# A change to a kernel

A Trainium2 kernel in Tile for eight cores. Each change is traced through the code before it is run; then its result is given, and at the end why.

## The inputs

From the reference program:

~~~python
kernel_name = 'mk_adj_resnorm_d2_adj_r2_3d3980'
~~~

The reference program's inputs, by name, type and shape, before any split over the cores:

~~~text
x: bfloat16 [64, 128, 128]
adj: bfloat16 [128, 128]
L0_gnn_W: bfloat16 [128, 384]
L1_gnn_Wg0: bfloat16 [128, 128]
L1_gnn_bg0: bfloat16 [128]
L1_gnn_Wg1: bfloat16 [128, 128]
L1_gnn_bg1: bfloat16 [128]
L1_gnn_Wih: bfloat16 [4, 512, 128]
L1_gnn_Whh: bfloat16 [4, 512, 128]
L1_gnn_bih: bfloat16 [4, 512]
L1_gnn_bhh: bfloat16 [4, 512]
~~~

## The kernel

This version passes the check below.

~~~python
import math
import concourse.bass as bass
from concourse import mybir
from concourse.libnrt import PhysicalAddress, get_dma_mask_from_physical, logical_to_physical_core_id
from concourse.masks import make_identity
BF = mybir.dt.bfloat16
F32 = mybir.dt.float32
ALU = mybir.AluOpType
ACTF = mybir.ActivationFunctionType
AX = mybir.AxisListType
ENG = mybir.EngineType
GATE = [1, 0, 3, 2]
ORDER = """
warm0:P0 warm1:P1 warm3:P2 warm2:P3 adjp:P4 mb:D M001:P5 adjT:A qk0:P6 mbT:D qk1:P7 qkT00:A qkT01:D M002:P0 qkT11:D
M003:P1 M000:P2 qkT10:A S00:P vp1:P3 qk2:P4 max03:D vaug1:A M101:P6 M102:P7 max02:D qkT20:A M100:P1 M103:P3 max00:D
S10:P qkT21:A max01:D M011:P0 M010:P2 max13:D M013:P4 mt0:P5 max11:D M012:P3 S01:P max12:D vp0:P6 mTp0:D max10:D
M111:P7 nm02:P nm03:P vaug0:D M112:P5 exp02:A mt1:P1 nm00:P nm01:P exp03:A mTp1:D M113:P6 M110:P3 exp00:A S11:P
exp01:A nm12:P nm10:P pv0:P1 exp12:A M201:P4 exp10:A M202:P2 rec0:D M203:P0 M200:P5 att0:D S20:P nm13:P y0:D qk3:P3
max21:D exp13:A M213:P1 nm11:P max22:D qkT31:A M212:P4 exp11:A M211:P6 max20:D M300:P2 qkT30:A max23:D pv1:P7 M210:P5
bn0:D M302:P3 mt2:P0 S21:P rec1:D mTp2:D att1:D nm22:P nm21:P ag0:D M303:P0 exp22:A y1:D M301:P7 rstd0:G S30:P exp21:A
bn1:D nm23:P vp2:P4 max30:D nm20:P exp23:A rp:P6 max32:D exp20:A nb0:G M311:P2 vp3:P1 vaug2:A max31:D M312:P3 rsb:A
M310:P5 max33:D pv2:P4 vaug3:A M313:P7 ag1:D rs:A S31:P x1_0:D rstd1:G mt3:P0 rec2:D mTp3:D z0:P1 xd0:S att2:D nm31:P
zT0:A nm30:P nm32:P y2:D exp31:A nb1:G nm33:P u0:P6 x1_1:D exp30:A exp33:A bn2:D z1:P0 xd1:S exp32:A h1_0:A zT1:D
pv3:P4 table:A ag2:D z2_0:P1 x1w00:S u1:P2 rec3:D z2T0:D rstd2:G att3:D u2_0:P5 h1_1:D hT0:A y3:D x1w10:S z2_1:P7
nb2:G x1_2:D X000:P36 z2T1:A bn3:D xd2:S z2:P0 ag3:D u2_1:P1 tg000:A zT2:D rstd3:G sg0000:A hT1:D u2:P4 c000:D
X200:P25 h1_2:A nb3:G x1_3:D th000:A z3:P7 h000:D tg200:A z2_2:P6 x1w21:S zT3:D xd3:S X010:P0 z2T2:A sg2000:A u3:P3
u2_2:P1 sg0100:A h1_3:D X011:P4 hT2:A c200:D tg010:A z2_3:P5 th200:A X400:P76 c010:D z2T3:D th010:A h200:D u2_3:P2
x1w31:S sg4000:A X210:P3 h010:D hT3:D tg400:A H011:P tg210:A X600:P10 sg2100:A c400:D tg011:A th400:A c210:D X211:P5
sg0110:A h400:D sg6000:A pr011:D X410:P7 tg600:A c011:D th210:A X411:P2 c600:D th011:A h210:D tg410:A th600:A h011:D
H211:P sg4100:A X021:P6 h600:D sg2110:A X020:P3 c410:D tg211:A X610:P4 th410:A pr211:D tg020:A X611:P1 sg0200:A h410:D
tg610:A c211:D sg6100:A c020:D H411:P th020:A X022:P0 th211:A c610:D sg4110:A h020:D h211:D H021:P tg411:A th610:A
X220:P7 pr411:D tg021:A X221:P5 sg0210:A h610:D c411:D sg2200:A H611:P pr021:D tg220:A th411:A c220:D tg611:A X222:P3
sg6110:A h411:D c021:D X420:P4 th220:A pr611:D th021:A X421:P2 h220:D tg420:A c611:D sg4200:A H221:P h021:D th611:A
X422:P6 c420:D tg221:A sg2210:A H022:P h611:D th420:A X620:P7 sg0220:A pr221:D h420:D tg022:A c221:D tg620:A H421:P
sg6200:A pr022:D X621:P1 th221:A c022:D tg421:A X622:P4 sg4210:A c620:D h221:D th022:A H222:P th620:A pr421:D h022:D
sg2220:A h620:D c421:D X030:P5 tg222:A H621:P th421:A X031:P0 tg030:A pr222:D sg0300:A h421:D sg6210:A c222:D H422:P
c030:D tg621:A th222:A X032:P7 th030:A pr621:D sg4220:A h222:D h030:D tg422:A c621:D X230:P2 H031:P th621:A pr422:D
yp03:P3 tg230:A sg2300:A h621:D tg031:A c422:D X231:P5 sg0310:A c230:D bn2030:D H622:P th422:A th230:A pr031:D X232:P1
h422:D tg622:A X033:P6 sg6220:A c031:D h230:D X430:P2 bn2032:D th031:A H231:P pr622:D X431:P0 h031:D sg4300:A bn2031:D
tg430:A H032:P tg231:A sg2310:A ag203:D X432:P4 sg0320:A c430:D X233:P2 c622:D tg032:A rstd203:G pr231:D th430:A
pr032:D th622:A h430:D c231:D h622:D H431:P th231:A c032:D X630:P5 tg431:A th032:A h231:D X631:P7 sg4310:A nbf03:G
o032:D H232:P sg6300:A tg630:A X433:P0 h032:D pr431:D c630:D yp43:P5 sg2320:A o031:D tg232:A th630:A H033:P c431:D
o030:A X632:P1 pr232:D h630:D c232:D th431:A bn2430:D tg033:A send03:G th232:A H631:P h431:D sg0330:A bn2432:D H432:P
h232:D tg631:A bn2431:D sg6310:A H233:P pr033:D sg4320:A X633:P3 ag243:D tg432:A tg233:A pr631:D sg2330:A rstd243:G
pr432:D c631:D c033:D pr233:D th631:A c432:D th033:A c233:D th432:A h631:D h033:D th233:A h432:D H632:P h233:D H433:P
o430:D sg6320:A nbf43:G yp01:P6 tg632:A o432:D tg433:A sg4330:A pr632:D bn2010:D o431:A store03:Q c632:D pr433:D
ag201:D th632:A send43:G c433:D rstd201:G h632:D th433:A H633:P h433:D sg6330:A yp41:P7 tg633:A nbf01:G o010:D pr633:D
send01:G bn2410:D c633:D ag241:D th633:A rstd241:G h633:D yp61:P4 nbf41:G o410:D bn2610:D store43:Q send41:G ag261:D
rstd261:G nbf61:G o610:D send61:G store01:Q store41:Q store61:Q
"""
ENGINES = {"P": "PE", "A": "ACT", "D": "DVE", "G": "POOL", "S": "SP", "Q": "Q"}
CLOCK = (1 / 1.2, 1 / 1.95)
TICK, TICK_AT, TICK_COLS = 3413.0, 1600.0, 3060.0
LAT = {"PE": 210, "ACT": 170, "DVE": 140, "POOL": 120, "SP": 2100, "Q": 0}
NBANK = 8
SLACK = 40.0
TWOS = [(0, 2), (2, 2), (4, 2), (6, 2)]
MIX = [(0, 4), (4, 2), (6, 2)]
LAYOUT = ([TWOS] * 4, [(0, 4), (4, 4)], MIX)
STAGGER = 2000.0
WARM = 4
PART = 2
def input_shard_spec():
    return {"x": (("core_a", "core_b", "hbm"), None, None)}
def a_ps(n):
    return n / 1.2 + 51
def a_sb(n):
    return n / 1.2 + 93
def d1(n):
    return (66 + n) / 0.96
def d2(n):
    return (66 + n / 2) / 0.96
class Op:
    def __init__(self, name, alts, fn, deps=(), banks=0, frees=(), after=0.0, tail=0.0):
        self.name, self.alts, self.fn = name, alts, fn
        self.deps = [d for d in deps if d is not None]
        self.banks, self.frees, self.after, self.tail = banks, list(frees), after, tail
        self.users, self.got, self.tiles = [], [], []
        self.cols, self.part, self.wire = 0, 1.0, 0.0
        self.act_deps = []
        for d in self.deps:
            d.users.append(self)
def arrange(ops):
    byname = {o.name: o for o in ops}
    plan = []
    for i, item in enumerate(ORDER.split()):
        name, how = item.split(":")
        o = byname[name]
        o.got = [int(b) for b in how[1:]]
        plan.append((i, ENGINES[how[0]], o))
    assert len(plan) == len(ops)
    return plan
def kernel(tc, ins, outs):
    nc = tc.nc
    P = 128
    AB, NP = 2, 4
    SB = PART
    NS = 8 // SB
    GROUPS, EARLY, LATE = LAYOUT
    x, adj, W = ins["x"], ins["adj"], ins["L0_gnn_W"]
    Wg0, bg0 = ins["L1_gnn_Wg0"], ins["L1_gnn_bg0"]
    Wg1, bg1 = ins["L1_gnn_Wg1"], ins["L1_gnn_bg1"]
    Wih, Whh = ins["L1_gnn_Wih"], ins["L1_gnn_Whh"]
    bih, bhh = ins["L1_gnn_bih"], ins["L1_gnn_bhh"]
    out = outs[0]
    sc = 1.0 / math.sqrt(32.0)
    AP_ = AB * P
    def flat(ap):
        return ap.rearrange("p a b -> p (a b)")
    def over_b(ap, n=AB):
        return ap.unsqueeze(1).to_broadcast([P, n, P])
    with (
        tc.sbuf_pool(name="const", bufs=1) as cp,
        tc.tile_pool(name="dr", bufs=1, space=bass.MemoryType.DRAM) as dp,
        tc.psum_pool(name="ps", bufs=1) as pp,
        tc.manual_schedule(),
    ):
        count = [0]
        def sb(shape, dt=BF, name="t"):
            count[0] += 1
            return cp.tile(shape, dt, name=f"{name}_{count[0]}")
        xt = [sb([P, AB, P], name="x") for i in range(NP)]
        adj_sb, W_sb = sb([P, P], name="adj"), sb([P, 384], name="W")
        wg0, wg1 = sb([P, P], name="wg0"), sb([P, P], name="wg1")
        b0r, b1r = sb([P, P], name="b0r"), sb([P, P], name="b1r")
        bias8 = sb([P, 4, P], name="bias8")
        xT = sb([P, 8, P], name="xT")
        wihT, whhT = sb([P, 4, 4, P], name="wihT"), sb([P, 3, 4, P], name="whhT")
        def load_t(dst, src):
            nc.sync.dma_start_transpose(dst.rearrange("p a b -> p (a b)").unsqueeze(1), src)
        for b in (0, 4):
            load_t(xT[:, b:b + 4], x[b:b + 4].rearrange("b t f -> (b t) f"))
        nc.scalar.dma_start(out=adj_sb[:], in_=adj[:, :])
        ident = sb([P, P], name="ident")
        make_identity(nc, ident[:])
        nc.gpsimd.dma_start(out=W_sb[:], in_=W[:, :])
        one = sb([P, 1], F32, name="one")
        nc.vector.memset(one[:], 1.0)
        warm_src = sb([P, 512], name="warm_src")
        nc.vector.memset(warm_src[:], 0.0)
        junk = sb([P, 1], F32, name="junk")
        nc.scalar.activation(junk[:], one[:], ACTF.Exp)
        for t in (b0r, b1r):
            nc.vector.memset(t[:], 0.0)
        nc.vector.memset(flat(bias8[:]), 0.0)
        onec = sb([P, 1], name="onec")
        nc.vector.memset(onec[:], 1.0)
        mhalf = sb([P, 4], F32, name="mhalf")
        nc.vector.memset(mhalf[:], -0.5)
        rs, rsb = sb([P, P], name="rs"), sb([P, AB, P], name="rsb")
        nc.vector.memset(rs[:], 0.0)
        nc.vector.memset(flat(rsb[:]), 0.0)
        NM = 4 * SB
        mTp = [sb([P, P], name="mTp") for s in range(NS)]
        for t in mTp:
            nc.vector.memset(t[:], 0.0)
        vaug = [sb([P, AB, 4, 33], name="vaug") for i in range(NP)]
        for v in vaug:
            nc.gpsimd.memset(v[:, :, :, 32:33], 1.0)
        msel = sb([P, NM, P], name="msel")
        nc.gpsimd.tensor_scalar(msel[:], ident[:, 0:NM].unsqueeze(2).to_broadcast([P, NM, P]), -1.0, 0.0, ALU.mult, ALU.add)
        e8 = sb([P, 4], name="e8")
        nc.vector.tensor_add(e8[:], ident[:, 0:4], ident[:, 4:8])
        eg = sb([P, 4], name="eg")
        for c in range(4):
            nc.vector.tensor_copy(eg[:, c:c + 1], e8[:, GATE[c]:GATE[c] + 1])
        for i in range(NP):
            nc.gpsimd.dma_start(out=xt[i][:], in_=x[AB * i:AB * i + AB].rearrange("b t f -> t b f"))
        load_t(wihT[:, 0:2].rearrange("p a c r -> p (a c) r"), Wih[0:2].rearrange("a r k -> (a r) k"))
        nc.sync.dma_start(out=b0r[0:1], in_=bg0[:].unsqueeze(0))
        nc.sync.dma_start(out=b1r[0:1], in_=bg1[:].unsqueeze(0))
        nc.sync.dma_start(out=bias8[0:4], in_=bih[:, :].rearrange("p (g h) -> g p h", g=4))
        nc.sync.dma_start(out=bias8[4:8], in_=bhh[:, :].rearrange("p (g h) -> g p h", g=4))
        nc.sync.dma_start(out=wg0[:], in_=Wg0[:, :])
        nc.sync.dma_start(out=wg1[:], in_=Wg1[:, :])
        load_t(whhT[:, 0:2].rearrange("p a c r -> p (a c) r"), Whh[1:3].rearrange("a r k -> (a r) k"))
        load_t(wihT[:, 2:4].rearrange("p a c r -> p (a c) r"), Wih[2:4].rearrange("a r k -> (a r) k"))
        load_t(whhT[:, 2], Whh[3])
        warm = pp.tile([P, 512], F32, name="warm", offset=7 * 2048)
        for _ in range(3):
            nc.tensor.matmul(warm[:], warm_src[:, 0:P], warm_src[:], start=True, stop=True)
        mb, adjT, mbT = sb([P, P], name="mb"), sb([P, P], name="adjT"), sb([P, P], name="mbT")
        qkT = [sb([P, 2, SB, P], name="qkT") for s in range(NS)]
        PT = [sb([P, 4, SB, P], name="PT") for s in range(NS)]
        mx = [sb([P, 4, SB], name="mx") for s in range(NS)]
        x1 = [sb([P, AB, P], name="x1") for i in range(NP)]
        x1w = [sb([P, 4, P], name="x1w") for _ in EARLY]
        hT = sb([P, 8, P], name="hT")
        ops = []
        now = [0.0]
        def op(name, alts, fn, deps=(), **kw):
            cols = alts.pop("cols", 0)
            part = alts.pop("part", 1.0)
            o = Op(name, alts, fn, deps, **kw)
            o.cols, o.part, o.bias = cols, part, now[0]
            ops.append(o)
            return o
        def pe(cols, extra=0, part=1.0):
            return {"PE": extra, "cols": cols, "part": part}
        def psum(o, k=0):
            return o.tiles[k]
        def copy(e, dst, src):
            (nc.scalar.copy if e == "ACT" else nc.vector.tensor_copy)(dst, src)
        def relu(e, dst, src):
            if e == "ACT":
                nc.scalar.activation(dst, src, ACTF.Relu)
            else:
                nc.vector.tensor_relu(dst, src)
        def both(n):
            return {"ACT": a_ps(n), "DVE": d1(n)}
        T0 = 2500.0
        XT = [3200.0, 3200.0, 4400.0, 4400.0]
        o_mb = op("mb", {"DVE": 102}, lambda e: nc.vector.tensor_scalar(mb[:], adj_sb[:], 0.0, -1e30, ALU.is_equal, ALU.mult), after=T0 + 300)
        o_adjp = op("adjp", pe(128), lambda e: nc.tensor.transpose(psum(o_adjp)[:].bitcast(BF)[:, 0:P], adj_sb[:], ident[:]), banks=1, after=T0 + 300)
        o_adjT = op("adjT", both(P), lambda e: copy(e, adjT[:], psum(o_adjp)[:].bitcast(BF)[:, 0:P]), [o_adjp], frees=[(o_adjp, 0)])
        o_mbT = op("mbT", {"DVE": 102}, lambda e: nc.vector.tensor_scalar(mbT[:], adjT[:], 0.0, -1e30, ALU.is_equal, ALU.mult), [o_adjT])
        o_rp = op("rp", pe(128), lambda e: nc.tensor.matmul(psum(o_rp)[0:1, 0:P], onec[:], adjT[:], start=True, stop=True), [o_adjT], banks=1)
        o_rs = op("rs", both(P), lambda e: copy(e, rs[0:1], psum(o_rp)[0:1, 0:P]), [o_rp], frees=[(o_rp, 0)])
        o_rsb = op("rsb", both(AP_), lambda e: copy(e, rsb[0:1], psum(o_rp)[0:1, 0:P].unsqueeze(1).to_broadcast([1, AB, P])), [o_rp], frees=[(o_rp, 0)])
        def project(i):
            s, q = divmod(i * AB, SB)
            def qk(e):
                for k in range(2):
                    nc.tensor.matmul(psum(o_qk)[:, AP_ * k:AP_ * k + AP_], W_sb[:, P * k:P * k + P], flat(xT[:, AB * i:AB * i + AB]), start=(k == 0), stop=(k == 1), skip_group_check=True)
            def vp(e):
                for b in range(AB):
                    nc.tensor.matmul(psum(o_vp)[:, P * b:P * b + P], xT[:, AB * i + b], W_sb[:, 256:384], start=(b == 0), stop=(b == AB - 1), skip_group_check=True)
            o_qk = op(f"qk{i}", pe(2 * AP_), qk, banks=1, after=XT[i])
            o_q = [op(f"qkT{i}{k}", both(AP_), lambda e, k=k: copy(e, qkT[s][:, k, q:q + AB], psum(o_qk)[:, AP_ * k:AP_ * k + AP_].rearrange("p (b t) -> p b t", b=AB)), [o_qk]) for k in range(2)]
            for o in o_q:
                o.frees = [(o_qk, 0)]
            o_vp = op(f"vp{i}", pe(AP_), vp, banks=1, after=XT[i])
            o_v = op(f"vaug{i}", both(AP_), lambda e: copy(e, vaug[i][:, :, :, 0:32], psum(o_vp)[:, 0:AP_].rearrange("p (b h d) -> p b h d", b=AB, h=4)), [o_vp], frees=[(o_vp, 0)])
            return o_q, o_v
        def scores(s, k, deps):
            def masks(e, h):
                nc.tensor.matmul(psum(o_m[h])[:, 0:SB * P], ident[:], over_b((mb if k == 0 else mbT)[:], SB), start=True, stop=False, skip_group_check=True)
            def fn(e):
                for b in range(SB):
                    for h in range(4):
                        r = slice(32 * h, 32 * h + 32)
                        nc.tensor.matmul(psum(o_m[h])[:, P * b:P * b + P], qkT[s][r, k, b], qkT[s][r, 1 - k, b], start=False, stop=(k == 0 and b == SB - 1), skip_group_check=True)
            o_m = []
            for h in range(4):
                o_m.append(op(f"M{s}{k}{h}", pe(SB * P), lambda e, h=h: masks(e, h), deps[:2], banks=1))
            return o_m, op(f"S{s}{k}", pe(SB * P, 220, 0.25), fn, o_m + deps[2:])
        def attend(s, qs, sig_after):
            o_s, o_sq = scores(s, 0, [o_mb, None] + qs)
            maxes = []
            for h in range(4):
                def mxf(e, h=h):
                    nc.vector.reduce_max(mx[s][:, h], psum(o_s[h])[:, 0:SB * P].rearrange("p (b t) -> p b t", b=SB), AX.X)
                maxes.append(op(f"max{s}{h}", {"DVE": d1(SB * P)}, mxf, [o_sq], frees=[(o_s[h], 0)]))
            o_mt = op(f"mt{s}", pe(128), lambda e: nc.tensor.transpose(psum(o_mt)[:].bitcast(BF)[0:NM, 0:P], flat(mx[s][:]), ident[:]), maxes, banks=1)
            o_m = op(f"mTp{s}", {"DVE": 131, "ACT": 158}, lambda e: copy(e, mTp[s][0:NM], psum(o_mt)[:].bitcast(BF)[0:NM, 0:P]), [o_mt], frees=[(o_mt, 0)])
            o_t, o_tq = scores(s, 1, [o_mbT, None] + qs)
            exps = []
            for h in range(4):
                def nm(e, h=h):
                    for b in range(SB):
                        nc.tensor.matmul(psum(o_t[h])[:, P * b:P * b + P], msel[:, SB * h + b], mTp[s][:], start=False, stop=(b == SB - 1), skip_group_check=True)
                o_n = op(f"nm{s}{h}", pe(SB * P), nm, [o_m, o_tq], after=6500.0)
                exps.append(op(f"exp{s}{h}", {"ACT": a_ps(SB * P)}, lambda e, h=h: nc.scalar.activation(flat(PT[s][:, h]), psum(o_t[h])[:, 0:SB * P], ACTF.Exp, scale=sc), [o_n], frees=[(o_t[h], 0)]))
            return exps
        per = SB // AB
        qv, exps = [], []
        for s in range(NS):
            now[0] = STAGGER * per * (NS - s)
            qv += [project(i) for i in range(per * s, per * s + per)]
            exps.append(attend(s, [o for q in qv[per * s:] for o in q[0]], None))
        now[0] = 0.0
        o_table = op("table", {"ACT": 1380}, lambda e: nc.scalar.activation(junk[:], one[:], ACTF.Sigmoid), [o for e in exps for o in e])
        now[0] = -1e6
        for k in range(WARM):
            o_k = op(f"warm{k}", pe(256), None, after=1600.0 + 100 * k, banks=1)
            o_k.fn = lambda e, o_k=o_k: nc.tensor.matmul(psum(o_k)[:, 0:256], warm_src[:, 0:P], warm_src[:, 0:256], start=True, stop=True)
            o_k.frees = [(o_k, 0)]
        now[0] = 0.0
        def body(i):
            now[0] = STAGGER * (NP - i)
            s, q0 = divmod(i * AB, SB)
            def pv(e):
                for b in range(AB):
                    for h in range(4):
                        o = b * 132 + h * 33
                        nc.tensor.matmul(psum(o_pv)[:, o:o + 33], PT[s][:, h, q0 + b], vaug[i][:, b, h], start=(b == 0 and h == 0), stop=(b == AB - 1 and h == 3), skip_group_check=True)
            rec = sb([P, 4 * AB], F32, name="rec")
            att, y = sb([P, AB, 4, 32], name="att"), sb([P, AB, P], name="y")
            st, mv = sb([P, AB, 6], F32, name="st"), sb([P, AB, 2], F32, name="mv")
            ve, rstd = sb([P, AB], F32, name="ve"), sb([P, AB], F32, name="rstd")
            nm_, nbi = sb([P, AB], F32, name="nm"), sb([P, AB], F32, name="nb")
            def pvv():
                return psum(o_pv)[:, 0:AB * 132].rearrange("p (c d) -> p c d", d=33)
            def bn(e):
                for b in range(AB):
                    nc.vector.bn_stats(st[:, b], y[:, b])
            def aggr(e):
                for b in range(AB):
                    nc.vector.bn_aggr(mv[:, b], st[:, b])
            def rst(e):
                nc.gpsimd.tensor_scalar_add(ve[:], mv[:, :, 1], 1e-5)
                nc.gpsimd.tensor_tensor(rstd[:], ve[:], mhalf[:, 0:AB], ALU.pow)
            def nbias(e):
                nc.gpsimd.tensor_scalar(nm_[:], mv[:, :, 0], -1.0, 0.0, ALU.mult, ALU.add)
                nc.gpsimd.tensor_tensor(nbi[:], nm_[:], rstd[:], ALU.mult)
            def apply(e):
                for b in range(AB):
                    if e == "ACT":
                        nc.scalar.activation(x1[i][:, b], y[:, b], ACTF.Identity, scale=rstd[:, b:b + 1], bias=nbi[:, b:b + 1])
                        continue
                    nc.vector.tensor_scalar(x1[i][:, b], y[:, b], mv[:, b, 0:1], rstd[:, b:b + 1], ALU.subtract, ALU.mult)
            o_pv = op(f"pv{i}", {"PE": 230}, pv, exps[s] + [qv[i][1]], banks=1)
            o_rec = op(f"rec{i}", {"DVE": 115}, lambda e: nc.vector.reciprocal(rec[:], pvv()[:, :, 32]), [o_pv])
            o_att = op(f"att{i}", {"DVE": 335}, lambda e: nc.vector.tensor_tensor(att[:].rearrange("p b h d -> p (b h) d"), pvv()[:, :, 0:32], rec[:].unsqueeze(2).to_broadcast([P, 4 * AB, 32]), ALU.mult), [o_rec], frees=[(o_pv, 0)])
            o_y = op(f"y{i}", {"DVE": 202}, lambda e: nc.vector.tensor_tensor(flat(y[:]), att[:].rearrange("p b h d -> p (b h d)"), flat(xt[i][:]), ALU.add), [o_att])
            o_bn = op(f"bn{i}", {"DVE": 404}, bn, [o_y])
            o_ag = op(f"ag{i}", {"DVE": 150}, aggr, [o_bn])
            o_r = op(f"rstd{i}", {"POOL": 950}, rst, [o_ag])
            o_nb = op(f"nb{i}", {"POOL": 450}, nbias, [o_r])
            o_x1 = op(f"x1_{i}", {"DVE": 446, "ACT": 774}, apply, [o_r])
            o_x1.act_deps = [o_nb]
            xd = dp.tile([AB, P, P], BF, name=f"xd{i}")
            o_d = op(f"xd{i}", {"SP": 60}, lambda e: nc.sync.dma_start(out=xd[:].rearrange("b t f -> t b f"), in_=x1[i][:]), [o_x1])
            o_w = []
            for f, (b0, nb) in enumerate(EARLY):
                lo, hi = max(b0, AB * i), min(b0 + nb, AB * i + AB)
                if lo < hi:
                    def wr(e, f=f, b0=b0, lo=lo, hi=hi):
                        nc.sync.dma_start(out=x1w[f][32 * (lo - b0):32 * (hi - b0)], in_=xd[lo - AB * i:hi - AB * i].rearrange("b (k j) f -> (b k) j f", j=4))
                    o_w.append(op(f"x1w{i}{f}", {"SP": 60}, wr, [o_d]))
            def z(e):
                for b in range(AB):
                    nc.tensor.matmul(psum(o_z)[:, P * b:P * b + P], x1[i][:, b], adjT[:], start=(b == 0), stop=(b == AB - 1), skip_group_check=True)
            zT, h1, z2T = sb([P, AB, P], name="zT"), sb([P, AB, P], name="h1"), sb([P, AB, P], name="z2T")
            def u(e):
                nc.tensor.matmul(psum(o_u)[:, 0:AP_], rs[:], over_b(b0r[:]), start=True, stop=False, skip_group_check=True)
                for b in range(AB):
                    nc.tensor.matmul(psum(o_u)[:, P * b:P * b + P], zT[:, b], wg0[:], start=False, stop=(b == AB - 1), skip_group_check=True)
            def z2(e):
                for b in range(AB):
                    nc.tensor.matmul(psum(o_z2)[:, P * b:P * b + P], h1[:, b], adjT[:], start=(b == 0), stop=(b == AB - 1), skip_group_check=True)
            def u2(e):
                nc.tensor.matmul(psum(o_u2)[:, 0:AP_], b1r[:], flat(rsb[:]), start=True, stop=False)
                nc.tensor.matmul(psum(o_u2)[:, 0:AP_], wg1[:], flat(z2T[:]), start=False, stop=True)
            o_z = op(f"z{i}", pe(AP_), z, [o_x1, o_adjT], banks=1)
            o_zT = op(f"zT{i}", both(AP_), lambda e: copy(e, flat(zT[:]), psum(o_z)[:, 0:AP_]), [o_z], frees=[(o_z, 0)])
            o_u = op(f"u{i}", pe(2 * AP_), u, [o_zT, o_rs], banks=1)
            o_h1 = op(f"h1_{i}", both(AP_), lambda e: relu(e, flat(h1[:]), psum(o_u)[:, 0:AP_]), [o_u], frees=[(o_u, 0)])
            o_z2 = op(f"z2_{i}", pe(AP_), z2, [o_h1], banks=1)
            o_z2T = op(f"z2T{i}", both(AP_), lambda e: copy(e, flat(z2T[:]), psum(o_z2)[:, 0:AP_]), [o_z2], frees=[(o_z2, 0)])
            o_u2 = op(f"u2_{i}", pe(2 * AP_), u2, [o_z2T, o_rsb], banks=1)
            o_hT = op(f"hT{i}", both(AP_), lambda e: relu(e, flat(hT[:, AB * i:AB * i + AB]), psum(o_u2)[:, 0:AP_]), [o_u2], frees=[(o_u2, 0)])
            return o_hT, o_w
        bodies = [body(i) for i in range(NP)]
        def cell(g, p, s, xs, shape, hout, h, gc, state, last_write, limit):
            n = math.prod(shape)
            first = h is None
            use = [1, 2, 3] if first else [0, 1, 2, 3]
            per = min(4, 512 // n)
            parts = [use[i:i + per] for i in range(0, len(use), per)]
            nk = len(use)
            def view(t):
                return t.rearrange("p (b n) -> p b n", b=shape[0]) if len(shape) == 2 else t
            def xpart(e):
                for j, gs in enumerate(parts):
                    ps = psum(o_xp, j)
                    k = len(gs)
                    nc.tensor.matmul(ps[:, 0:k * n].rearrange("p (a n) -> p a n", n=n), bias8[:, p], eg[:, gs[0]:gs[0] + k].unsqueeze(2).to_broadcast([P, k, n]), start=True, stop=False, skip_group_check=True)
                    for a, c in enumerate(gs):
                        nc.tensor.matmul(view(ps[:, a * n:a * n + n]), wihT[:, p, GATE[c]], xs, start=False, stop=(first and a == k - 1), skip_group_check=True)
            def hpart(e):
                for j, gs in enumerate(parts):
                    for a, c in enumerate(gs):
                        nc.tensor.matmul(psum(o_xp, j)[:, a * n:a * n + n], whhT[:, p - 1, GATE[c]], h[1][:], start=False, stop=(a == len(gs) - 1), skip_group_check=True)
            o_xp = op(f"X{g}{p}{s}", pe(2 * nk * n), xpart, [limit] + last_write, banks=len(parts))
            dep = o_xp
            if not first:
                dep = op(f"H{g}{p}{s}", pe(nk * n), hpart, [o_xp, h[0]])
            if first:
                gc = sb([P, 2, n], name="gc")
            sg = sb([P, 3, n], name="sg")
            acts = []
            for j, gs in enumerate(parts):
                sig = [c for c in gs if c < 3]
                if sig:
                    o_a = op(f"sg{g}{p}{s}{j}", {"ACT": a_ps(len(sig) * n)}, lambda e, j=j, sig=sig: nc.scalar.activation(flat(sg[:, sig[0]:sig[-1] + 1]), psum(o_xp, j)[:, 0:len(sig) * n], ACTF.Sigmoid), [dep, o_table], frees=[(o_xp, j)])
                    acts.append(o_a)
                if 3 in gs:
                    q = (len(gs) - 1) * n
                    o_a = op(f"tg{g}{p}{s}", {"ACT": a_ps(n)}, lambda e, j=j, q=q: nc.scalar.activation(gc[:, 1], psum(o_xp, j)[:, q:q + n], ACTF.Tanh), [dep, o_table], frees=[(o_xp, j)])
                    acts.append(o_a)
            o_tg = acts[-1]
            gn = sb([P, 2, n], name="gc")
            if first:
                o_c = op(f"c{g}{p}{s}", {"DVE": d2(n)}, lambda e: nc.vector.tensor_tensor(gn[:, 0], sg[:, 1], gc[:, 1], ALU.mult), acts)
            else:
                pr = sb([P, 2, n], name="pr")
                o_pr = op(f"pr{g}{p}{s}", {"DVE": d2(2 * n)}, lambda e: nc.vector.tensor_tensor(flat(pr[:]), flat(sg[:, 0:2]), flat(gc[:]), ALU.mult), acts + [state])
                o_c = op(f"c{g}{p}{s}", {"DVE": d2(n)}, lambda e: nc.vector.tensor_tensor(gn[:, 0], pr[:, 0], pr[:, 1], ALU.add), [o_pr])
            th = sb([P, n], name="th")
            o_th = op(f"th{g}{p}{s}", {"ACT": a_sb(n)}, lambda e: nc.scalar.activation(th[:], gn[:, 0], ACTF.Tanh), [o_c])
            if hout is None:
                hn = sb([P, n], name="hn")
                o_h = op(f"h{g}{p}{s}", {"DVE": d2(n)}, lambda e: nc.vector.tensor_tensor(hn[:], sg[:, 2], th[:], ALU.mult), [o_th])
            else:
                hn = None
                o_h = op(f"h{g}{p}{s}", {"DVE": d1(n)}, lambda e: nc.vector.tensor_tensor(hout, view(sg[:, 2]), view(th[:]), ALU.mult), [o_th])
            return (o_h, hn), gn, o_c, o_tg
        write = [[bodies[b // AB][0]] for b in range(8)]
        last = []
        def layer(p):
            w = p + 1
            nw = P // w
            made = [None] * 8
            for b0, nb in GROUPS[p]:
                now[0] = STAGGER * (NP - b0 / AB)
                hv = hT[:, b0:b0 + nb]
                deps = [o for b in range(b0, b0 + nb) for o in write[b]]
                deps = list(dict.fromkeys(deps))
                if P % w == 0:
                    fl = hv.rearrange("p b (k j) -> p (b k) j", j=w)
                    cols = [fl[:, :, j] for j in range(w)]
                    shape = [nb * nw]
                else:
                    v = hv[:, :, 0:nw * w].rearrange("p b (k j) -> p b k j", j=w)
                    cols = [v[:, :, :, j] for j in range(w)]
                    shape = [nb, nw]
                h, gc, state = None, None, None
                sigs = [None, None]
                for s in range(w):
                    h, gc, state, sig = cell(b0, p, s, cols[s], shape, cols[s] if s == w - 1 else None, h, gc, state, deps, sigs[-2])
                    sigs.append(sig)
                for b in range(b0, b0 + nb):
                    made[b] = h[0]
            for b in range(8):
                write[b] = [made[b]]
            last.append(made)
        for p in range(4):
            layer(p)
        begun = [False]
        sends = []
        def gather(k, ev, dst):
            sem = cc.sems[k]
            for arm in tc.SwitchCoreId([ENG.Pool, ENG.SP], n=256):
                def phys(rank):
                    return logical_to_physical_core_id(arm.logical - arm.logical % 8 + rank, arm.node_id_4, trn_type="TRN2")
                me, root = arm.logical % 8, phys(0)
                if me:
                    to = PhysicalAddress.from_phys(root)
                    cc.remote_dma(ev[:, me], ev[:, 0], remote_sem=sem, pid=to.pnc, routing_id=to.rid,
                                  dma_engine_mask=get_dma_mask_from_physical(arm.pa.phys, root))
                else:
                    cc.wait_entry_barrier(synchronizes=[ev[:, 1:8]])
                    n = sum(get_dma_mask_from_physical(phys(r), root).bit_count() for r in range(1, 8))
                    cc.wait_inc(sem, n, acquire=[ev[:, 1:8]])
                    nc.sync.dma_start(out=dst, in_=ev[:])
        def finish(b0, nb, j0, nj, layer):
            now[0] = 0.0
            f = [i for i, (a, n) in enumerate(EARLY) if a <= b0 < a + n][0]
            q, rows, kk = 32 * (b0 - EARLY[f][0]), 32 * nb, 32 * EARLY[f][1]
            deps = list(dict.fromkeys(last[layer][b0:b0 + nb]))
            deps += [w for i in range(NP) if AB * i < EARLY[f][0] + EARLY[f][1] and EARLY[f][0] < AB * i + AB for w in bodies[i][1]]
            fl = hT[:, b0:b0 + nb].rearrange("p b (k j) -> p (b k) j", j=4)
            def yp(e):
                ps = psum(o_yp)
                nc.tensor.matmul(ps[0:rows, 0:nj * P], ident[0:kk, q:q + rows], flat(x1w[f][0:kk, j0:j0 + nj]), start=True, stop=False, skip_group_check=True)
                for j in range(nj):
                    nc.tensor.matmul(ps[0:rows, P * j:P * j + P], fl[:, :, j0 + j], ident[:], start=False, stop=(j == nj - 1), skip_group_check=True)
            st, mv = sb([rows, nj, 6], F32, name="st2"), sb([rows, nj, 2], F32, name="mv2")
            ve, rstd = sb([rows, nj], F32, name="ve2"), sb([rows, nj], F32, name="rstd2")
            nm_, nbi = sb([rows, nj], F32, name="nm2"), sb([rows, nj], F32, name="nb2")
            ev = sb([rows, 8, nj * P], name="every")
            k = len(sends)
            sends.append(ev)
            def ag(e):
                for j in range(nj):
                    nc.vector.bn_aggr(mv[:, j], st[:, j])
            def rst(e):
                nc.gpsimd.tensor_scalar_add(ve[:], mv[:, :, 1], 1e-5)
                nc.gpsimd.tensor_tensor(rstd[:], ve[:], mhalf[0:rows, 0:nj], ALU.pow)
            def nbias(e):
                nc.gpsimd.tensor_scalar(nm_[:], mv[:, :, 0], -1.0, 0.0, ALU.mult, ALU.add)
                nc.gpsimd.tensor_tensor(nbi[:], nm_[:], rstd[:], ALU.mult)
            def apply(e, j):
                src = psum(o_yp)[0:rows, P * j:P * j + P]
                if e == "ACT":
                    nc.scalar.activation(ev[:, 0, P * j:P * j + P], src, ACTF.Identity, scale=rstd[:, j:j + 1], bias=nbi[:, j:j + 1])
                else:
                    nc.vector.tensor_scalar(ev[:, 0, P * j:P * j + P], src, mv[:, j, 0:1], rstd[:, j:j + 1], ALU.subtract, ALU.mult)
            o_yp = op(f"yp{b0}{nj}", pe(2 * nj * P, 200 if rows < P else 0), yp, deps, banks=1)
            bns = [op(f"bn2{b0}{nj}{j}", {"DVE": 198}, lambda e, j=j: nc.vector.bn_stats(st[:, j], psum(o_yp)[0:rows, P * j:P * j + P]), [o_yp]) for j in range(nj)]
            o_ag = op(f"ag2{b0}{nj}", {"DVE": 75 * nj}, ag, bns)
            o_r = op(f"rstd2{b0}{nj}", {"POOL": 600 + 200 * nj}, rst, [o_ag])
            o_nb = op(f"nbf{b0}{nj}", {"POOL": 450}, nbias, [o_r])
            aps = [op(f"o{b0}{nj}{j}", {"DVE": 319, "ACT": 344}, lambda e, j=j: apply(e, j), [o_r], frees=[(o_yp, 0)]) for j in range(nj)]
            for o in aps:
                o.act_deps = [o_nb]
            dst = out[:, :, :].rearrange("(r b) (k j) f -> b k r j f", r=8, j=4)[b0:b0 + nb, :, :, j0:j0 + nj].rearrange("b k r j f -> (b k) r (j f)")
            o_s = op(f"send{b0}{nj}", {"POOL": 100}, lambda e: gather(k, ev, dst), aps)
            o_st = op(f"store{b0}{nj}", {"Q": max({3: 2185, 1: 1456}[nj] * rows / P, 1100.0)}, lambda e: None, [o_s], tail=1450.0)
            o_st.wire = 3200.0
        for b0, nb in EARLY:
            finish(b0, nb, 0, 3, 2)
        for b0, nb in LATE:
            finish(b0, nb, 3, 1, 3)
        plan = arrange(ops)
        def emit(part):
            for start, e, o in part:
                o.tiles = [pp.tile([P, 512], F32, name=f"{o.name}_{j}", offset=2048 * b) for j, b in enumerate(o.got)]
                o.fn(e)
        cut = [o.name for _, _, o in plan].index("table")
        emit(plan[:cut])
        with tc.collective(replica_groups=[list(range(8))], shared_outs=[e[:] for e in sends], sems=len(sends)) as cc:
            emit(plan[cut:])
~~~

## The check

Each version is built for the chip and then run in the instruction-level simulator with its race detector on. The run must end, and the outputs must be finite and agree with the reference within bounds. A version can fail by a data race, a semaphore race, a deadlock, NaN or inf, wrong values, a read of memory that it has not written, or a refusal by the build. The simulator fills memory that was never written with NaN and refuses most reads of bytes that still belong to an earlier tile. Tile gives a tile its slot at its first write; tiles of one tag take their slots in the order in which the code first writes them, while other ready work may be reordered; a deadlock over slots is found when the kernel is built.

## Change 1, to the kernel above

~~~diff
--- before.py
+++ after.py
@@ -11,42 +11,41 @@
 ENG = mybir.EngineType
 GATE = [1, 0, 3, 2]
 ORDER = """
-warm0:P0 warm1:P1 warm3:P2 warm2:P3 adjp:P4 mb:D M001:P5 adjT:A qk0:P6 mbT:D qk1:P7 qkT00:A qkT01:D M002:P0 qkT11:D
-M003:P1 M000:P2 qkT10:A S00:P vp1:P3 qk2:P4 max03:D vaug1:A M101:P6 M102:P7 max02:D qkT20:A M100:P1 M103:P3 max00:D
-S10:P qkT21:A max01:D M011:P0 M010:P2 max13:D M013:P4 mt0:P5 max11:D M012:P3 S01:P max12:D vp0:P6 mTp0:D max10:D
-M111:P7 nm02:P nm03:P vaug0:D M112:P5 exp02:A mt1:P1 nm00:P nm01:P exp03:A mTp1:D M113:P6 M110:P3 exp00:A S11:P
-exp01:A nm12:P nm10:P pv0:P1 exp12:A M201:P4 exp10:A M202:P2 rec0:D M203:P0 M200:P5 att0:D S20:P nm13:P y0:D qk3:P3
-max21:D exp13:A M213:P1 nm11:P max22:D qkT31:A M212:P4 exp11:A M211:P6 max20:D M300:P2 qkT30:A max23:D pv1:P7 M210:P5
-bn0:D M302:P3 mt2:P0 S21:P rec1:D mTp2:D att1:D nm22:P nm21:P ag0:D M303:P0 exp22:A y1:D M301:P7 rstd0:G S30:P exp21:A
-bn1:D nm23:P vp2:P4 max30:D nm20:P exp23:A rp:P6 max32:D exp20:A nb0:G M311:P2 vp3:P1 vaug2:A max31:D M312:P3 rsb:A
-M310:P5 max33:D pv2:P4 vaug3:A M313:P7 ag1:D rs:A S31:P x1_0:D rstd1:G mt3:P0 rec2:D mTp3:D z0:P1 xd0:S att2:D nm31:P
-zT0:A nm30:P nm32:P y2:D exp31:A nb1:G nm33:P u0:P6 x1_1:D exp30:A exp33:A bn2:D z1:P0 xd1:S exp32:A h1_0:A zT1:D
-pv3:P4 table:A ag2:D z2_0:P1 x1w00:S u1:P2 rec3:D z2T0:D rstd2:G att3:D u2_0:P5 h1_1:D hT0:A y3:D x1w10:S z2_1:P7
-nb2:G x1_2:D X000:P36 z2T1:A bn3:D xd2:S z2:P0 ag3:D u2_1:P1 tg000:A zT2:D rstd3:G sg0000:A hT1:D u2:P4 c000:D
-X200:P25 h1_2:A nb3:G x1_3:D th000:A z3:P7 h000:D tg200:A z2_2:P6 x1w21:S zT3:D xd3:S X010:P0 z2T2:A sg2000:A u3:P3
-u2_2:P1 sg0100:A h1_3:D X011:P4 hT2:A c200:D tg010:A z2_3:P5 th200:A X400:P76 c010:D z2T3:D th010:A h200:D u2_3:P2
-x1w31:S sg4000:A X210:P3 h010:D hT3:D tg400:A H011:P tg210:A X600:P10 sg2100:A c400:D tg011:A th400:A c210:D X211:P5
-sg0110:A h400:D sg6000:A pr011:D X410:P7 tg600:A c011:D th210:A X411:P2 c600:D th011:A h210:D tg410:A th600:A h011:D
-H211:P sg4100:A X021:P6 h600:D sg2110:A X020:P3 c410:D tg211:A X610:P4 th410:A pr211:D tg020:A X611:P1 sg0200:A h410:D
-tg610:A c211:D sg6100:A c020:D H411:P th020:A X022:P0 th211:A c610:D sg4110:A h020:D h211:D H021:P tg411:A th610:A
-X220:P7 pr411:D tg021:A X221:P5 sg0210:A h610:D c411:D sg2200:A H611:P pr021:D tg220:A th411:A c220:D tg611:A X222:P3
-sg6110:A h411:D c021:D X420:P4 th220:A pr611:D th021:A X421:P2 h220:D tg420:A c611:D sg4200:A H221:P h021:D th611:A
-X422:P6 c420:D tg221:A sg2210:A H022:P h611:D th420:A X620:P7 sg0220:A pr221:D h420:D tg022:A c221:D tg620:A H421:P
-sg6200:A pr022:D X621:P1 th221:A c022:D tg421:A X622:P4 sg4210:A c620:D h221:D th022:A H222:P th620:A pr421:D h022:D
-sg2220:A h620:D c421:D X030:P5 tg222:A H621:P th421:A X031:P0 tg030:A pr222:D sg0300:A h421:D sg6210:A c222:D H422:P
-c030:D tg621:A th222:A X032:P7 th030:A pr621:D sg4220:A h222:D h030:D tg422:A c621:D X230:P2 H031:P th621:A pr422:D
-yp03:P3 tg230:A sg2300:A h621:D tg031:A c422:D X231:P5 sg0310:A c230:D bn2030:D H622:P th422:A th230:A pr031:D X232:P1
-h422:D tg622:A X033:P6 sg6220:A c031:D h230:D X430:P2 bn2032:D th031:A H231:P pr622:D X431:P0 h031:D sg4300:A bn2031:D
-tg430:A H032:P tg231:A sg2310:A ag203:D X432:P4 sg0320:A c430:D X233:P2 c622:D tg032:A rstd203:G pr231:D th430:A
-pr032:D th622:A h430:D c231:D h622:D H431:P th231:A c032:D X630:P5 tg431:A th032:A h231:D X631:P7 sg4310:A nbf03:G
-o032:D H232:P sg6300:A tg630:A X433:P0 h032:D pr431:D c630:D yp43:P5 sg2320:A o031:D tg232:A th630:A H033:P c431:D
-o030:A X632:P1 pr232:D h630:D c232:D th431:A bn2430:D tg033:A send03:G th232:A H631:P h431:D sg0330:A bn2432:D H432:P
-h232:D tg631:A bn2431:D sg6310:A H233:P pr033:D sg4320:A X633:P3 ag243:D tg432:A tg233:A pr631:D sg2330:A rstd243:G
-pr432:D c631:D c033:D pr233:D th631:A c432:D th033:A c233:D th432:A h631:D h033:D th233:A h432:D H632:P h233:D H433:P
-o430:D sg6320:A nbf43:G yp01:P6 tg632:A o432:D tg433:A sg4330:A pr632:D bn2010:D o431:A store03:Q c632:D pr433:D
-ag201:D th632:A send43:G c433:D rstd201:G h632:D th433:A H633:P h433:D sg6330:A yp41:P7 tg633:A nbf01:G o010:D pr633:D
-send01:G bn2410:D c633:D ag241:D th633:A rstd241:G h633:D yp61:P4 nbf41:G o410:D bn2610:D store43:Q send41:G ag261:D
-rstd261:G nbf61:G o610:D send61:G store01:Q store41:Q store61:Q
+warm2:P0 warm3:P1 warm1:P2 warm0:P3 adjp:P4 mb:D M001:P5 adjT:D qk0:P6 M000:P7 mbT:D qk1:P0 qkT00:D qkT01:A M002:P1
+qkT10:A M003:P2 S00:P qkT11:D vp0:P3 M103:P4 max03:D qk2:P6 vaug0:A max02:D M100:P0 M102:P2 qkT21:A M101:P3 max00:D
+S10:P max01:D M011:P1 qkT20:A M013:P7 max12:D mt0:P5 M012:P6 max10:D mTp0:A M010:P2 S01:P max11:D nm0:P M110:P5
+max13:D exp00:A M113:P0 M111:P3 exp02:A mt1:P4 M112:P2 exp01:A S11:P mTp1:D exp03:A nm1:P M202:P6 exp10:A pv0:P4
+M200:P1 exp12:A M203:P7 rec0:D M201:P5 exp13:A S20:P att0:D exp11:A vp1:P2 max23:D vp2:P0 y0:G qk3:P4 vaug1:A max20:D
+M212:P3 vaug2:A M211:P7 max21:D pv1:P2 qkT30:A M302:P1 max22:D qkT31:A M210:P0 M303:P5 rec1:D bn0:D mt2:P6 M213:P4
+mTp2:A S21:P att1:D nm2:P ag0:D M300:P6 y1:D exp21:A M301:P2 rstd0:G S30:P bn1:D exp23:A vp3:P7 exp22:A max32:D
+M311:P4 exp20:A M312:P3 max31:D vaug3:A nb0:G M313:P1 M310:P0 max30:D S31:P pv2:P2 max33:D x1_0:A rp:P7 ag1:D mt3:P6
+rec2:D rstd1:G rs:D mTp3:A att2:D rsb:A z0:P5 xd0:S nm3:P y2:D zT0:A exp31:A bn2:D nb1:G u0:P6 exp30:A x1_1:D exp32:A
+exp33:A h1_0:D z1:P2 ag2:D pv3:P7 table:A xd1:S zT1:D z2_0:P5 rstd2:G x1w00:S rec3:D z2T0:D u1:P4 att3:D u2_0:P0 nb2:G
+x1_2:D h1_1:A y3:D z2_1:P3 hT0:A xd2:S z2:P1 bn3:D x1w10:S X000:P62 z2T1:A ag3:D zT2:A rstd3:G u2_1:P5 tg000:A u2:P7
+nb3:G x1_3:D sg0000:A x1w21:S hT1:A z3:P4 c000:D h1_2:A xd3:S X200:P03 zT3:D th000:A h000:D z2_2:P1 u3:P2 tg200:A
+z2T2:D X010:P6 sg2000:A h1_3:D u2_2:P5 sg0100:A X011:P7 c200:D hT2:A x1w31:S tg010:A z2_3:P4 th200:A X400:P31 c010:D
+z2T3:D th010:A h200:D u2_3:P0 h010:D sg4000:A X210:P2 hT3:D tg400:A H011:P sg2100:A X600:P56 c400:D tg210:A tg011:A
+th400:A c210:D X211:P4 th210:A h400:D tg600:A sg6000:A h210:D X410:P3 sg0110:A X411:P0 c600:D tg410:A th600:A pr011:D
+H211:P sg4100:A h600:D tg211:A sg2110:A c011:D c410:D X610:P1 th011:A pr211:D th410:A X611:P2 h011:D tg610:A c211:D
+sg6100:A h410:D X020:P6 th211:A H411:P c610:D tg020:A h211:D X021:P5 th610:A sg0200:A X220:P7 h610:D tg411:A X221:P3
+sg4110:A c020:D H611:P sg2200:A pr411:D tg220:A X022:P4 th020:A sg6110:A c411:D X222:P1 h020:D tg611:A c220:D H021:P
+th411:A pr611:D th220:A tg021:A h411:D sg0210:A c611:D h220:D X420:P6 pr021:D th611:A H221:P X421:P0 tg420:A c021:D
+sg4200:A h611:D X422:P7 th021:A sg2210:A c420:D h021:D X620:P2 tg221:A th420:A H022:P pr221:D sg6200:A X621:P5 h420:D
+tg620:A c221:D tg022:A H421:P th221:A c620:D X622:P6 sg0220:A h221:D th620:A H222:P sg4210:A pr022:D h620:D tg421:A
+c022:D sg2220:A H621:P pr421:D tg222:A th022:A c421:D sg6210:A pr222:D h022:D tg621:A c222:D th421:A X030:P3 pr621:D
+X031:P2 h421:D th222:A c621:D tg030:A H422:P sg0300:A h222:D th621:A X032:P4 c030:D sg4220:A X230:P0 tg422:A X231:P1
+th030:A h621:D tg230:A yp03:P5 sg2300:A h030:D pr422:D c230:D H031:P H622:P c422:D th230:A bn2032:D X232:P3 tg031:A
+bn2030:D th422:A h230:D sg0310:A bn2031:D tg622:A H231:P h422:D sg6220:A ag203:D X430:P7 tg231:A pr031:D sg2310:A
+X033:P0 pr622:D rstd203:G c031:D sg4300:A X431:P2 c622:D tg430:A pr231:D th031:A X233:P6 th622:A c430:D c231:D X432:P1
+h031:D th430:A h622:D th231:A H032:P h430:D X630:P7 h231:D nbf03:G sg0320:A o031:D H431:P tg032:A H232:P sg6300:A
+o032:D tg630:A X631:P4 tg431:A o030:D tg232:A X632:P7 sg4310:A pr032:D sg2320:A c630:D yp43:P5 pr431:D c032:D th630:A
+pr232:D X433:P2 send03:G c431:D th032:A h630:D c232:D th431:A h032:D H631:P bn2430:D th232:A H033:P h431:D tg631:A
+bn2432:D sg6310:A H432:P bn2431:D X633:P3 sg0330:A h232:D tg432:A pr631:D tg033:A ag243:D H233:P sg4320:A c631:D
+tg233:A rstd243:G pr432:D th631:A pr033:D sg2330:A c432:D h631:D c033:D th432:A pr233:D H632:P th033:A h432:D tg632:A
+c233:D sg6320:A h033:D H433:P nbf43:G th233:A pr632:D sg4330:A h233:D tg433:A c632:D store03:Q o431:A o432:D yp01:P4
+pr433:D th632:A bn2010:D o430:A h632:D c433:D H633:P send43:G th433:A ag201:D sg6330:A rstd201:G h433:D tg633:A
+yp41:P0 pr633:D c633:D bn2410:D nbf01:G th633:A o010:D ag241:D h633:D send01:G rstd241:G yp61:P1 bn2610:D nbf41:G
+o410:D ag261:D send41:G rstd261:G store43:Q nbf61:G o610:D send61:G store01:Q store41:Q store61:Q
 """
 ENGINES = {"P": "PE", "A": "ACT", "D": "DVE", "G": "POOL", "S": "SP", "Q": "Q"}
 CLOCK = (1 / 1.2, 1 / 1.95)
@@ -150,15 +149,15 @@
         rs, rsb = sb([P, P], name="rs"), sb([P, AB, P], name="rsb")
         nc.vector.memset(rs[:], 0.0)
         nc.vector.memset(flat(rsb[:]), 0.0)
-        NM = 4 * SB
         mTp = [sb([P, P], name="mTp") for s in range(NS)]
-        for t in mTp:
-            nc.vector.memset(t[:], 0.0)
+        mx = sb([P, NS, 4, 32], name="mx")
+        nc.vector.memset(mx[:].rearrange("p s h c -> p (s h c)"), 0.0)
         vaug = [sb([P, AB, 4, 33], name="vaug") for i in range(NP)]
         for v in vaug:
             nc.gpsimd.memset(v[:, :, :, 32:33], 1.0)
-        msel = sb([P, NM, P], name="msel")
-        nc.gpsimd.tensor_scalar(msel[:], ident[:, 0:NM].unsqueeze(2).to_broadcast([P, NM, P]), -1.0, 0.0, ALU.mult, ALU.add)
+        e32, msel = sb([P, SB], name="e32"), sb([P, SB, P], name="msel")
+        nc.vector.tensor_reduce(e32[:], ident[:].rearrange("p (h c) -> p c h", h=4)[:, 0:SB], AX.X, ALU.add)
+        nc.gpsimd.tensor_scalar(msel[:], e32[:].unsqueeze(2).to_broadcast([P, SB, P]), -1.0, 0.0, ALU.mult, ALU.add)
         e8 = sb([P, 4], name="e8")
         nc.vector.tensor_add(e8[:], ident[:, 0:4], ident[:, 4:8])
         eg = sb([P, 4], name="eg")
@@ -182,7 +181,6 @@
         mb, adjT, mbT = sb([P, P], name="mb"), sb([P, P], name="adjT"), sb([P, P], name="mbT")
         qkT = [sb([P, 2, SB, P], name="qkT") for s in range(NS)]
         PT = [sb([P, 4, SB, P], name="PT") for s in range(NS)]
-        mx = [sb([P, 4, SB], name="mx") for s in range(NS)]
         x1 = [sb([P, AB, P], name="x1") for i in range(NP)]
         x1w = [sb([P, 4, P], name="x1w") for _ in EARLY]
         hT = sb([P, 8, P], name="hT")
@@ -243,23 +241,25 @@
             o_m = []
             for h in range(4):
                 o_m.append(op(f"M{s}{k}{h}", pe(SB * P), lambda e, h=h: masks(e, h), deps[:2], banks=1))
-            return o_m, op(f"S{s}{k}", pe(SB * P, 220, 0.25), fn, o_m + deps[2:])
+            return o_m, op(f"S{s}{k}", pe(SB * P, 0, 0.25), fn, o_m + deps[2:])
         def attend(s, qs, sig_after):
             o_s, o_sq = scores(s, 0, [o_mb, None] + qs)
             maxes = []
             for h in range(4):
                 def mxf(e, h=h):
-                    nc.vector.reduce_max(mx[s][:, h], psum(o_s[h])[:, 0:SB * P].rearrange("p (b t) -> p b t", b=SB), AX.X)
+                    nc.vector.reduce_max(mx[:, s, h, 0:SB], psum(o_s[h])[:, 0:SB * P].rearrange("p (b t) -> p b t", b=SB), AX.X)
                 maxes.append(op(f"max{s}{h}", {"DVE": d1(SB * P)}, mxf, [o_sq], frees=[(o_s[h], 0)]))
-            o_mt = op(f"mt{s}", pe(128), lambda e: nc.tensor.transpose(psum(o_mt)[:].bitcast(BF)[0:NM, 0:P], flat(mx[s][:]), ident[:]), maxes, banks=1)
-            o_m = op(f"mTp{s}", {"DVE": 131, "ACT": 158}, lambda e: copy(e, mTp[s][0:NM], psum(o_mt)[:].bitcast(BF)[0:NM, 0:P]), [o_mt], frees=[(o_mt, 0)])
+            o_mt = op(f"mt{s}", pe(128), lambda e: nc.tensor.transpose(psum(o_mt)[:].bitcast(BF)[:, 0:P], flat(mx[:, s]), ident[:]), maxes, banks=1)
+            o_m = op(f"mTp{s}", {"DVE": 131, "ACT": 158}, lambda e: copy(e, mTp[s][:], psum(o_mt)[:].bitcast(BF)[:, 0:P]), [o_mt], frees=[(o_mt, 0)])
             o_t, o_tq = scores(s, 1, [o_mbT, None] + qs)
             exps = []
+            def nm(e):
+                for b in range(SB):
+                    for h in range(4):
+                        r = slice(32 * h, 32 * h + 32)
+                        nc.tensor.matmul(psum(o_t[h])[:, P * b:P * b + P], msel[r, b], mTp[s][r], start=False, stop=(b == SB - 1), skip_group_check=True)
+            o_n = op(f"nm{s}", pe(SB * P, 0, 0.25), nm, [o_m, o_tq], after=3500.0)
             for h in range(4):
-                def nm(e, h=h):
-                    for b in range(SB):
-                        nc.tensor.matmul(psum(o_t[h])[:, P * b:P * b + P], msel[:, SB * h + b], mTp[s][:], start=False, stop=(b == SB - 1), skip_group_check=True)
-                o_n = op(f"nm{s}{h}", pe(SB * P), nm, [o_m, o_tq], after=6500.0)
                 exps.append(op(f"exp{s}{h}", {"ACT": a_ps(SB * P)}, lambda e, h=h: nc.scalar.activation(flat(PT[s][:, h]), psum(o_t[h])[:, 0:SB * P], ACTF.Exp, scale=sc), [o_n], frees=[(o_t[h], 0)]))
             return exps
         per = SB // AB
@@ -308,16 +308,16 @@
                     if e == "ACT":
                         nc.scalar.activation(x1[i][:, b], y[:, b], ACTF.Identity, scale=rstd[:, b:b + 1], bias=nbi[:, b:b + 1])
                         continue
-                    nc.vector.tensor_scalar(x1[i][:, b], y[:, b], mv[:, b, 0:1], rstd[:, b:b + 1], ALU.subtract, ALU.mult)
+                    (nc.vector if e == "DVE" else nc.gpsimd).tensor_scalar(x1[i][:, b], y[:, b], mv[:, b, 0:1], rstd[:, b:b + 1], ALU.subtract, ALU.mult)
             o_pv = op(f"pv{i}", {"PE": 230}, pv, exps[s] + [qv[i][1]], banks=1)
             o_rec = op(f"rec{i}", {"DVE": 115}, lambda e: nc.vector.reciprocal(rec[:], pvv()[:, :, 32]), [o_pv])
             o_att = op(f"att{i}", {"DVE": 335}, lambda e: nc.vector.tensor_tensor(att[:].rearrange("p b h d -> p (b h) d"), pvv()[:, :, 0:32], rec[:].unsqueeze(2).to_broadcast([P, 4 * AB, 32]), ALU.mult), [o_rec], frees=[(o_pv, 0)])
-            o_y = op(f"y{i}", {"DVE": 202}, lambda e: nc.vector.tensor_tensor(flat(y[:]), att[:].rearrange("p b h d -> p (b h d)"), flat(xt[i][:]), ALU.add), [o_att])
+            o_y = op(f"y{i}", {"DVE": 202, "POOL": 625}, lambda e: (nc.vector if e == "DVE" else nc.gpsimd).tensor_tensor(flat(y[:]), att[:].rearrange("p b h d -> p (b h d)"), flat(xt[i][:]), ALU.add), [o_att])
             o_bn = op(f"bn{i}", {"DVE": 404}, bn, [o_y])
             o_ag = op(f"ag{i}", {"DVE": 150}, aggr, [o_bn])
             o_r = op(f"rstd{i}", {"POOL": 950}, rst, [o_ag])
             o_nb = op(f"nb{i}", {"POOL": 450}, nbias, [o_r])
-            o_x1 = op(f"x1_{i}", {"DVE": 446, "ACT": 774}, apply, [o_r])
+            o_x1 = op(f"x1_{i}", {"DVE": 446, "ACT": 774, "POOL": 1530}, apply, [o_r])
             o_x1.act_deps = [o_nb]
             xd = dp.tile([AB, P, P], BF, name=f"xd{i}")
             o_d = op(f"xd{i}", {"SP": 60}, lambda e: nc.sync.dma_start(out=xd[:].rearrange("b t f -> t b f"), in_=x1[i][:]), [o_x1])
~~~

### Trace

1. The hunks, in order.
 - `ORDER` is replaced: new issue order, new PSUM banks, `nm{s}` in place of `nm{s}{h}`, and `y0:G`.
 - The setup drops `NM` and the `mTp` memsets. It adds one `mx` of [128, 4, 4, 32] with a memset, `e32` of [128, 2], and `msel` of [128, 2, 128].
 - The list of per-`s` `mx` tiles is removed.
 - The cost of `S` goes from 220 to 0. `reduce_max` writes `mx[:, s, h, 0:SB]`. The transpose and the `mTp` copy cover 128 rows. `nm` becomes one op of eight 32-row matmuls over four banks.
 - `apply` and `y` gain a Pool form.

2. Does the new plan match the ops? `assert len(plan) == len(ops)` needs as many entries as ops. The sixteen old `nm` entries become `nm0`, `nm1`, `nm2` and `nm3`, and the code makes one `op(f"nm{s}", ...)` per `s`. The other names are the old set reordered. `arrange` does not check dependencies, so order and banks need tracing by hand.

3. Banks, first stretch. The four warms take 0, 1, 2, 3, then `adjp` 4, `M001` 5, `qk0` 6, `M000` 7. `qk1` reuses 0 after `warm2`, which has no reader.
 - `M002` takes 1 and `M003` takes 2; `S00` follows `qkT00` and `qkT01`.
 - `M103` takes 4 after `adjT` has read `adjp`. `qk2` takes 6 after `qkT01`. `M100` takes 0 after `qkT11`. `M102` takes 2 after `max03`. `M101` takes 3 after `vaug0`.
 - `M011` takes 1 after `max02`, `M013` 7 after `max00`, `mt0` 5 after `max01`, `M012` 6 after `qkT20`, `M010` 2 after `max12`.
 - `S01` follows all four, then `nm0`, which also follows `mTp0`. Each new owner follows the old tile's last reader.

4. Middle of attention. `M110` takes 5 after `mTp0`, `M113` 0 after `max10`, `M111` 3 after `max11`, `mt1` 4 after `max13`, `M112` 2 after `exp00`.
 - `M202` takes 6 after `exp02`, `pv0` 4 after `mTp1`, `M200` 1 after `exp01`, `M203` 7 after `exp03`, `M201` 5 after `exp10`.
 - `vp1` takes 2 after `exp12`, `vp2` 0 after `exp13`, `qk3` 4 after `att0`.
 - `S31` uses banks 0, 4, 3, 1, free after `exp20`, `exp23`, `exp22`, `max32`.
 - `rp` takes 7 after `vaug3`; `rs:D` and `rsb:A` read it before `pv3:P7`.

5. GNN and the first cells. `X000:P62` needs `hT0`, and follows `h1_0` (bank 6) and `zT1` (bank 2). With n=256 its parts are gates [1,2] in 6 and [3] in 2; `tg000` releases 2 before `u3:P2`, and `sg0000` releases 6 before `X010:P6`.
 - `X200:P03` follows `hT0` and `z2T1`. `X400:P31` follows `tg200` and `z2T2`. `X600:P56` follows `hT2` and `tg010`.
 - `x1w00`, `x1w10`, `x1w21` and `x1w31` each follow their `xd`.

6. Late cells. `X030:P3` follows `tg221` and `h022`; `X230:P0` follows `tg421` and `h222`; `X430:P7` follows `tg422` and `h422`; `X630:P7` follows `tg430` and `h622`.
 - `yp03:P5` follows `tg621`, `h022` and `h222`. `yp43:P5` follows `o030`, the last reader of `yp03`.
 - `yp01:P4` follows `sg6310`; `yp41:P0` follows `tg033` and `h433`; `yp61:P1` follows `sg4320` and `h633`.
 - Each gate read on a later sub-step follows its `H`, down to `H633`, `sg6330`, `tg633`. No read precedes its write and no bank is retaken early.

7. Do the ACT normalisations have their bias? `x1_0:A` follows `nb0:G`; `o431:A` and `o430:A` follow `nbf43:G`. The other `x1` and `o` entries are on D, which reads `mv` and `rstd`. The sends follow their `o` entries and all come after `table`, inside the collective. Their creation order, hence `cc.sems[k]`, is unchanged.

8. Is `mx` fully written before the transpose? `nc.vector.memset(mx[:].rearrange(...), 0.0)` covers 4·4·32 = 512 columns. For s=0, h=1, `reduce_max` then writes columns 32 and 33. `flat(mx[:, s])` is [128, 128], so the transpose puts head h, batch b in row 32h+b and zero elsewhere. Its bf16 output has 128 contiguous elements from a bank start, the paired case that the Trainium skill's PSUM page says lands correctly. The copy writes all of `mTp[s]`, so the removed memset leaves no gap.

9. Does the selector subtract the right maximum? `ident` viewed as `p c h` with c of 32, cut to c=0..1 and summed over h, gives 1 exactly where p % 32 equals c. `msel[p, b, :]` is then -1 on p = b, 32+b, 64+b, 96+b. For h=3, b=1, rows 96..127 hold one nonzero, row 97, so the product is minus `mTp[97, t]`, the maximum of that head and batch. This is the old subtraction. First and last heads use rows 0..31 and 96..127, with both operands starting alike.

10. Can row tiles collide in PSUM? The Trainium skill's PSUM page says different row tiles must not write one bank × quadrant together. In `nm`, head h always uses row tile 32h and `psum(o_t[h])`, so four row tiles go to four banks. For s=0 these are 2, 1, 6, 7. The two batches of one bank share a row tile and use columns 0:128 and 128:256. The bank's earlier `S` matmuls also use row tile h. The start stays in `masks`, and `stop` falls on b=1 of each bank.

11. Is the Pool form legal? `y0:G` reads `att` and `xt[0]`, both SBUF bf16, and writes SBUF `y`; Pool touches no PSUM. `bn0:D` reads `y` later, and Tile orders it. No `x1` entry uses G, so that branch is idle.

12. Is `tensor_reduce(e32[:], ..., AX.X, ALU.add)` accepted? It is a free-axis reduction on Vector, which is legal; its input is [128, 2, 4] and its output [128, 2]. The output is bf16 with an add, so a builder check on low-precision accumulation could object. Values are exactly 0 or 1, so numerics are safe. The Trainium skill states no refusal for a bf16 output here, and the printed lines do not decide that check. This stays open as the main risk.

13. Forecast: a pass is the likelier result. The bank order, the selector arithmetic and the row-tile placement all hold. The riskiest new memory access is the `nm` write from four row tiles, closed by `psum(o_t[h])` with `r = slice(32 * h, 32 * h + 32)`. The one competing outcome is a build refusal at the bf16 add-reduction.

Verdict before the run: it passes the check (chance of passing: 68 in 100).

### Result

The version was refused by the build.

~~~text
ValueError: Not accumulating in float32! This might be a precision bug. Fix or silence `with nc.allow_low_precision(reason=...):`
~~~

## Trying a fix

Step 12 found this: the refusal "Not accumulating in float32!" fits the added `tensor_reduce(e32[:], ..., AX.X, ALU.add)`, whose output `e32` takes the default bf16. The sum needs an F32 output; `msel` can stay bf16. The other printed reduce calls are `reduce_max`, which add nothing.

~~~diff
--- before.py
+++ after.py
@@ -156,5 +156,5 @@
         for v in vaug:
             nc.gpsimd.memset(v[:, :, :, 32:33], 1.0)
-        e32, msel = sb([P, SB], name="e32"), sb([P, SB, P], name="msel")
+        e32, msel = sb([P, SB], F32, name="e32"), sb([P, SB, P], name="msel")
         nc.vector.tensor_reduce(e32[:], ident[:].rearrange("p (h c) -> p c h", h=4)[:, 0:SB], AX.X, ALU.add)
         nc.gpsimd.tensor_scalar(msel[:], e32[:].unsqueeze(2).to_broadcast([P, SB, P]), -1.0, 0.0, ALU.mult, ALU.add)
~~~

With `e32` in F32 the add-reduction accumulates in float32, so its refusal should go. The Pool `tensor_scalar` then reads F32 and writes bf16 `msel`, whose values are only 0 and -1, exact in both. The tile grows by 4 bytes per partition before padding, which is small. The remaining risk is a fault that the refusal hid, in the new bank order or the row-tiled `nm`; both were traced as sound, so a pass is likelier. Chance of passing: 87 in 100.

The patched version passed the check.

The run confirms that giving `e32` an F32 output removes the refusal, and that the rest of the change passes the check as written; the patched version was not run on a chip. The patch cures the fault for the check: the sum is now written to a float32 tile, which is what the refusal asks for. It gives up no part of the change and adds no order, and `msel` stays bf16. No other printed place needs the same mend.

## Why change 1 failed

The rule comes from the message: here a `tensor_reduce` with `ALU.add` has to write a float32 output unless it stands under `nc.allow_low_precision(reason=...)`, and the build looks at dtype and operation, not at values. The helper `def sb(shape, dt=BF, name="t")` supplies bf16 where no dtype is given. Before the change nothing could meet the rule, because `msel` was built straight from `ident[:, 0:NM]` with no add reduction. The sums of 0 and 1 would be exact in bf16 too.

On a chip. The build refuses this version, so no program exists and nothing reaches a chip.

The trace in hindsight. Step 12 went wrong in its weighing. It found the right instruction and wrote "The output is bf16 with an add, so a builder check on low-precision accumulation could object", then left it open because "the printed lines do not decide that check". Step 13 ranked the refusal below a pass.

The exact values settle only the numerics, as the step said. Finding no stated refusal is no evidence that the build accepts the instruction. The step had itself raised such a check, and `dt=BF` together with `ALU.add` is the plain case for it. Nothing in the passing kernel showed an add reduction into bf16 being accepted: `reduce_max` into a bf16 `mx` is a maximum, and `e8` is made by an elementwise `tensor_add`. That contrast was available in the printed code.

The selector and row-tile steps, 9 and 10, hold when recounted, and the patched version passes with the lines they trace unchanged apart from the dtype of `e32`.

To carry over. When a change adds a `tensor_reduce` with `ALU.add`, read the output tile's dtype, helper default included: outside `nc.allow_low_precision(reason=...)` this builder refuses a bf16 output even where the sums are exact, and a bf16 `reduce_max` that builds is no evidence for it.
